# Attention main loop and epilogue of the fast kernel rescheduled from half-pair steps to whole head pairs, with matching buffer counts

A Trainium2 kernel in Tile, reviewed for correctness before it was run.

## The reference

~~~python
import numpy as np
import jax
import jax.numpy as jnp
def _softmax(x, axis=-1):
    return jax.nn.softmax(x, axis=axis)
def _gelu(x):
    return jax.nn.gelu(x, approximate=True)
def _silu(x):
    return jax.nn.silu(x)
def _sigmoid(x):
    return jax.nn.sigmoid(x)
def _layernorm(x, axis=-1, eps=1e-5):
    m = jnp.mean(x, axis=axis, keepdims=True)
    v = jnp.var(x, axis=axis, keepdims=True)
    return (x - m) / jnp.sqrt(v + eps)
def _scatter_add(tgt, idx, src, axis=0):
    return tgt.at[idx].add(src)
def _segment_sum(src, seg, n):
    return jax.ops.segment_sum(src, seg, n)
kernel_name = 'mk_adj_resnorm_d2_adj_512_b98d68'
def setup_inputs(seed: int = 0):
    np.random.seed(seed)
    _w = jnp.asarray
    def _rec_inputs():
        import jax
        import jax.numpy as jnp
        _gk = jax.random.key(seed)
        x = -0.0002928 + 1 * jax.random.normal(jax.random.fold_in(_gk, 1), (32, 512, 512), jnp.float32)
        _a = jax.random.bernoulli(jax.random.fold_in(_gk, 2), 0.0625, (512, 512))
        _a = jnp.logical_or(_a, jnp.swapaxes(_a, -1, -2))
        _a = jnp.logical_or(_a, jnp.eye(512, dtype=bool))
        _af = _a.astype(jnp.float32)
        adj = _af
        return x, adj
    x, adj = _rec_inputs()
    def _L0_gnn_setup():
        import jax, jax.numpy as jnp
        import numpy as np
        B, N, D = (4, 2048, 512)
        H, HD = (8, 64)
        key = jax.random.key(seed)
        ks = jax.random.split(key, 6)
        x = jax.random.normal(ks[0], (B, N, D), dtype=jnp.float32)
        adj = (jax.random.uniform(ks[1], (N, N)) < 0.1).astype(jnp.float32)
        adj = jnp.maximum(adj, jnp.eye(N, dtype=jnp.float32))
        s = 0.02
        Wq = jax.random.normal(ks[2], (D, H * HD), dtype=jnp.float32) * s
        Wk = jax.random.normal(ks[3], (D, H * HD), dtype=jnp.float32) * s
        Wv = jax.random.normal(ks[4], (D, H * HD), dtype=jnp.float32) * s
        bq = jnp.zeros((H * HD,), dtype=jnp.float32)
        bk = jnp.zeros((H * HD,), dtype=jnp.float32)
        bv = jnp.zeros((H * HD,), dtype=jnp.float32)
        return {'x': x, 'adj': adj, 'Wq': Wq, 'bq': bq, 'Wk': Wk, 'bk': bk, 'Wv': Wv, 'bv': bv}
    _L0_gnn_all = _L0_gnn_setup()
    _L0_gnn_in = {k: v for k, v in _L0_gnn_all.items() if k in ('Wq', 'bq', 'Wk', 'bk', 'Wv', 'bv', )}
    del _L0_gnn_all
    def _L1_gnn_setup():
        import jax, jax.numpy as jnp
        import numpy as np
        B, N, D, O = (8, 4096, 512, 512)
        key = jax.random.key(seed)
        k1, k2, k3, k4 = jax.random.split(key, 4)
        x = jax.random.normal(k1, (B, N, D), dtype=jnp.float32)
        adj = jax.random.uniform(k2, (N, N), dtype=jnp.float32)
        weight = jax.random.normal(k3, (D, O), dtype=jnp.float32) * 0.02
        bias = jax.random.normal(k4, (O,), dtype=jnp.float32) * 0.02
        return {'x': x, 'adj': adj, 'weight': weight, 'bias': bias}
    _L1_gnn_all = _L1_gnn_setup()
    _L1_gnn_in = {k: v for k, v in _L1_gnn_all.items() if k in ('weight', 'bias', )}
    del _L1_gnn_all
    return {
        "x": x,
        "adj": adj,
        "L0_gnn_Wq": _L0_gnn_in["Wq"],
        "L0_gnn_bq": _L0_gnn_in["bq"],
        "L0_gnn_Wk": _L0_gnn_in["Wk"],
        "L0_gnn_bk": _L0_gnn_in["bk"],
        "L0_gnn_Wv": _L0_gnn_in["Wv"],
        "L0_gnn_bv": _L0_gnn_in["bv"],
        "L1_gnn_weight": _L1_gnn_in["weight"],
        "L1_gnn_bias": _L1_gnn_in["bias"],
    }
def reference(x, adj, L0_gnn_Wq, L0_gnn_bq, L0_gnn_Wk, L0_gnn_bk, L0_gnn_Wv, L0_gnn_bv, L1_gnn_weight, L1_gnn_bias):
    import jax
    import jax.numpy as jnp
    def _L0_gnn_ref(x, adj, Wq, bq, Wk, bk, Wv, bv):
        import jax, jax.numpy as jnp
        import numpy as np
        B, N, D = (4, 2048, 512)
        H, HD = (8, 64)
        b, n, _ = x.shape
        q = (x @ Wq + bq).reshape(b, n, H, HD)
        k = (x @ Wk + bk).reshape(b, n, H, HD)
        v = (x @ Wv + bv).reshape(b, n, H, HD)
        scores = jnp.einsum('bihd,bjhd->bhij', q, k) / jnp.sqrt(jnp.float32(HD))
        mask = jnp.where(adj == 0, jnp.float32(-1000000000.0), jnp.float32(0.0))
        scores = scores + mask[None, None, :, :]
        weights = jax.nn.softmax(scores, axis=-1)
        out = jnp.einsum('bhij,bjhd->bihd', weights, v)
        return out.reshape(b, n, H * HD)
    def _L1_gnn_ref(x, adj, weight, bias):
        import jax, jax.numpy as jnp
        import numpy as np
        B, N, D, O = (8, 4096, 512, 512)
        y = jnp.einsum('nm,bmd->bnd', adj, x)
        out = jnp.einsum('bnd,do->bno', y, weight) + bias
        return out
    x = _layernorm(x + _L0_gnn_ref(x, adj, L0_gnn_Wq, L0_gnn_bq, L0_gnn_Wk, L0_gnn_bk, L0_gnn_Wv, L0_gnn_bv), axis=-1)
    x = _layernorm(x + _L1_gnn_ref(x, adj, L1_gnn_weight, L1_gnn_bias), axis=-1)
    return x
~~~

## The kernel before

This version passed the check below.

~~~python
from contextlib import ExitStack
import concourse.bass as bass
import concourse.tile as tile
from concourse import mybir
from concourse.masks import make_identity
from concourse._compat import with_exitstack
FP = mybir.dt.float32
FR = mybir.dt.float32r
I32 = mybir.dt.int32
U8 = mybir.dt.uint8
AF = mybir.ActivationFunctionType
ALU = mybir.AluOpType
AX = mybir.AxisListType
EPS = 1e-5
NEG = -1.0e9
P = 128
HD = 64
GROUP = 4
BOUND = 1.0e20
def load_row(nc, pool, v, name):
    t = pool.tile([P, v.shape[0]], FP, name=name)
    nc.sync.dma_start(t, bass.AP(tensor=v.tensor, offset=v.offset, ap=[[0, P], [1, v.shape[0]]]))
    return t
def load_col(nc, pool, v, name):
    t = pool.tile([P, v.shape[0] // P], FP, name=name)
    nc.sync.dma_start(t, v.rearrange("(c p) -> p c", p=P))
    return t
def load_weight(pool, w, name, queue):
    t = pool.tile([P, w.shape[0] // P, w.shape[1]], FP, name=name)
    queue.dma_start(t, w.rearrange("(c p) f -> p c f", p=P))
    return t
@with_exitstack
def general_kernel(ctx: ExitStack, tc, x, adj, Wq, bq, Wk, bk, Wv, bv, W1, b1, out):
    nc = tc.nc
    B, N, D = x.shape
    H = Wq.shape[1] // HD
    NB, DB = N // P, D // P
    root = float(HD) ** 0.5
    consts = ctx.enter_context(tc.tile_pool(name="g_consts", bufs=1))
    work = ctx.enter_context(tc.tile_pool(name="g_work", bufs=1))
    psum = ctx.enter_context(tc.tile_pool(name="g_psum", bufs=1, space=bass.MemoryType.PSUM))
    ident = consts.tile([P, P], FP, name="g_ident")
    make_identity(nc, ident)
    eps = consts.tile([P, 1], FP, name="g_eps")
    nc.gpsimd.memset(eps, EPS)
    wq = load_weight(consts, Wq, "g_wq", nc.scalar)
    wk = load_weight(consts, Wk, "g_wk", nc.sync)
    wv = load_weight(consts, Wv, "g_wv", nc.scalar)
    w1 = load_weight(consts, W1, "g_w1", nc.scalar)
    bq_c = load_col(nc, consts, bq, "g_bq")
    bk_c = load_col(nc, consts, bk, "g_bk")
    bv_r = load_row(nc, consts, bv, "g_bv")
    b1_r = load_row(nc, consts, b1, "g_b1")
    adj_s = consts.tile([P, NB, N], FP, name="g_adj")
    nc.sync.dma_start(adj_s, adj.rearrange("(c p) m -> p c m", p=P))
    mask = consts.tile([P, NB, N], FP, name="g_mask")
    nc.vector.tensor_scalar(mask, adj_s, 0.0, NEG * root, op0=ALU.is_equal, op1=ALU.mult)
    def transpose(dst, src):
        for c in range(NB):
            pt = psum.tile([P, NB, P], FP, name="g_pt")
            for m in range(NB):
                nc.tensor.transpose(pt[:, m, :], src[:, c, m * P:(m + 1) * P], ident)
            nc.vector.tensor_copy(dst[:, :, c * P:(c + 1) * P], pt)
    def product(dst, left, right, bias=None, col=None):
        for r in range(NB):
            pm = psum.tile([P, N], FP, name="g_pm")
            for d in range(DB):
                nc.tensor.matmul(pm, left[:, d, r * P:(r + 1) * P], right[:, d, :],
                                 start=(d == 0), stop=(d == DB - 1))
            if bias is not None:
                nc.vector.tensor_add(dst[:, r, :], pm, bias)
            elif col is not None:
                nc.vector.tensor_scalar(dst[:, r, :], pm, col[:, r:r + 1], None, op0=ALU.add)
            else:
                nc.vector.tensor_copy(dst[:, r, :], pm)
    def norm(rows):
        stat = work.tile([P, NB, 2], FP, name="g_stat")
        for c in range(NB):
            st = work.tile([P, nc.vector.BN_STATS_DIM], FP, name="g_bnst")
            nc.vector.bn_stats(st, rows[:, c, :])
            nc.vector.bn_aggr(stat[:, c, :], st)
        rstd = work.tile([P, NB], FP, name="g_rstd")
        nc.scalar.activation(rstd, stat[:, :, 1], AF.Sqrt, bias=eps)
        nc.vector.reciprocal(rstd, rstd)
        for c in range(NB):
            nc.vector.tensor_scalar(rows[:, c, :], rows[:, c, :], stat[:, c, 0:1], rstd[:, c:c + 1],
                                    op0=ALU.subtract, op1=ALU.mult)
    adjT = consts.tile([P, NB, N], FP, name="g_adjT")
    transpose(adjT, adj_s)
    with tc.For_i(0, B, 1) as b:
        rows = work.tile([P, NB, D], FP, name="g_x")
        nc.sync.dma_start(rows, x[bass.ds(b, 1)].rearrange("o (c p) d -> p (o c) d", p=P))
        flip = work.tile([P, NB, N], FP, name="g_flip")
        transpose(flip, rows)
        q = work.tile([P, NB, N], FP, name="g_q")
        k = work.tile([P, NB, N], FP, name="g_k")
        v = work.tile([P, NB, D], FP, name="g_v")
        product(q, wq, flip, col=bq_c)
        product(k, wk, flip, col=bk_c)
        product(v, flip, wv, bias=bv_r)
        for c in range(NB):
            for h in range(H):
                lanes, hp = slice((h % 2) * HD, (h % 2 + 1) * HD), h // 2
                ps = psum.tile([P, N], FP, name="g_ps")
                nc.tensor.matmul(ps, q[lanes, hp, c * P:(c + 1) * P], k[lanes, hp, :], start=True, stop=True)
                neg = work.tile([P, N], FP, name="g_neg")
                nmax = work.tile([P, 1], FP, name="g_nmax")
                total = work.tile([P, 1], FP, name="g_sum")
                nc.vector.tensor_tensor_reduce(neg, ps, mask[:, c, :], scale=-1.0 / root, scalar=3.0e38,
                                               op0=ALU.add, op1=ALU.min, accum_out=nmax)
                e = work.tile([P, 1, N], FP, name="g_e")
                nc.scalar.activation(e[:, 0, :], neg, AF.Exp, bias=nmax, scale=-1.0, accum_out=total)
                pt = psum.tile([P, NB, P], FP, name="g_pt")
                for j in range(NB):
                    nc.tensor.transpose(pt[:, j, :], e[:, 0, j * P:(j + 1) * P], ident)
                et = work.tile([P, NB, P], FP, name="g_et")
                nc.vector.tensor_copy(et, pt)
                po = psum.tile([P, HD], FP, name="g_po")
                for j in range(NB):
                    nc.tensor.matmul(po, et[:, j, :], v[:, j, h * HD:(h + 1) * HD],
                                     start=(j == 0), stop=(j == NB - 1))
                nc.vector.reciprocal(total, total)
                att = work.tile([P, HD], FP, name="g_att")
                nc.vector.tensor_scalar(att, po, total, None, op0=ALU.mult)
                row = rows[:, c, h * HD:(h + 1) * HD]
                nc.vector.tensor_add(row, row, att)
        norm(rows)
        y = work.tile([P, NB, N], FP, name="g_flip")
        product(y, rows, adjT)
        for c in range(NB):
            nc.vector.tensor_add(rows[:, c, :], rows[:, c, :], b1_r)
        z = work.tile([P, NB, D], FP, name="g_v")
        product(z, y, w1)
        nc.vector.tensor_add(rows, rows, z)
        norm(rows)
        nc.sync.dma_start(out[bass.ds(b, 1)].rearrange("o (c p) d -> p (o c) d", p=P), rows)
def gnn_resnorm_kernel(tc, *args):
    nc = tc.nc
    with tc.tile_pool(name="verdict", bufs=1) as keep:
        verdict = keep.tile([1, 1], I32, name="verdict")
        fast_kernel(tc, verdict, *args)
        amiss = nc.values_load(verdict[0:1, 0:1], min_val=0, max_val=1,
                               skip_runtime_bounds_check_because="it is a comparison's result, 0 or 1")
        with tc.If(amiss > 0):
            general_kernel(tc, *args)
@with_exitstack
def fast_kernel(ctx: ExitStack, tc, verdict, x, adj, Wq, bq, Wk, bk, Wv, bv, W1, b1, out):
    nc = tc.nc
    B, N, D = x.shape
    H = Wq.shape[1] // HD
    HP = H // 2
    NB = N // P
    DB = D // P
    assert N == 512 and D == 512 and H * HD == D
    root = float(HD) ** 0.5
    consts = ctx.enter_context(tc.tile_pool(name="consts", bufs=1))
    work = ctx.enter_context(tc.tile_pool(name="work", bufs=2))
    psum = ctx.enter_context(tc.tile_pool(name="psum", bufs=1, space=bass.MemoryType.PSUM))
    ctx.enter_context(tc.manual_schedule())
    def bank(*shape):
        return psum.tile([P, *shape], FP, name="bank", tag="bank", bufs=3)
    X = {}
    def load(b, by_block=False):
        X[b] = work.tile([P, NB, D], FP, name="xs", bufs=4)
        if by_block:
            for c in range(NB):
                nc.sync.dma_start(X[b][:, c, :], x[b, c * P:(c + 1) * P, :])
        else:
            nc.sync.dma_start(X[b], x[b].rearrange("(c p) d -> p c d", p=P))
    load(0, by_block=True)
    wq = load_weight(consts, Wq, "wq", nc.sync)
    wk = load_weight(consts, Wk, "wk", nc.sync)
    bq_c = load_col(nc, consts, bq, "bq_c")
    bk_c = load_col(nc, consts, bk, "bk_c")
    adj_s = work.tile([P, NB, N], FP, name="yT", bufs=1)
    nc.sync.dma_start(adj_s, adj.rearrange("(c p) m -> p c m", p=P))
    wv = load_weight(consts, Wv, "wv", nc.sync)
    bv_r = load_row(nc, consts, bv, "bv_r")
    for b in range(1, min(3, B)):
        load(b)
    w1 = load_weight(consts, W1, "w1", nc.sync)
    b1_r = load_row(nc, consts, b1, "b1_r")
    ident = consts.tile([P, P], FP, name="ident")
    make_identity(nc, ident)
    ones = consts.tile([P, P // GROUP], FP, name="ones")
    nc.gpsimd.memset(ones, 1.0)
    eps = consts.tile([P, 1], FP, name="eps")
    nc.gpsimd.memset(eps, EPS)
    sums = consts.tile([P, B * (H // GROUP)], FP, name="sums")
    inverses = consts.tile([P, NB, GROUP], FP, name="inverses")
    nc.gpsimd.memset(inverses, 0.0)
    adjT = consts.tile([P, NB, N], FR, name="adjT")
    inexact = consts.tile([P, NB], FP, name="inexact")
    edge = consts.tile([P, NB, N], U8, name="edge")
    def adjacency(c):
        pt = bank(NB, P)
        for m in range(NB):
            nc.tensor.transpose(pt[:, m, :], adj_s[:, c, m * P:(m + 1) * P], ident)
        block = adjT[:, :, c * P:(c + 1) * P]
        nc.vector.tensor_copy(block, pt)
        cut = work.tile([P, NB, P], FP, name="attT", bufs=3)
        nc.vector.tensor_tensor(cut, pt, block.bitcast(FP), op=ALU.not_equal)
        nc.vector.tensor_reduce(inexact[:, c:c + 1], cut, axis=AX.XY, op=ALU.add)
        nc.vector.tensor_scalar(edge[:, :, c * P:(c + 1) * P], pt, 0.0, None, op0=ALU.not_equal)
    XT, QT, KT, V = {}, {}, {}, {}
    def x_transpose(b, c):
        if c == 0:
            XT[b] = work.tile([P, DB, N], FP, name="xT", bufs=1)
        pt = bank(DB, P)
        for d in range(DB):
            nc.tensor.transpose(pt[:, d, :], X[b][:, c, d * P:(d + 1) * P], ident)
        nc.scalar.activation(XT[b][:, :, c * P:(c + 1) * P], pt, AF.Copy)
    def project_qk(b, hp, which):
        w, bias, store, name = (wq, bq_c, QT, "qT") if which == 0 else (wk, bk_c, KT, "kT")
        if hp == 0:
            store[b] = work.tile([P, HP, N], FP, name=name)
        pm = bank(N)
        for d in range(DB):
            nc.tensor.matmul(pm, w[:, d, hp * P:(hp + 1) * P], XT[b][:, d, :],
                             start=(d == 0), stop=(d == DB - 1))
        if which == 0:
            nc.scalar.activation(store[b][:, hp, :], pm, AF.Identity, bias=bias[:, hp:hp + 1])
        else:
            nc.vector.tensor_scalar(store[b][:, hp, :], pm, bias[:, hp:hp + 1], None, op0=ALU.add)
    def project_v(b, c):
        if c == 0:
            V[b] = work.tile([P, NB, D], FP, name="v")
        pm = bank(D)
        for d in range(DB):
            nc.tensor.matmul(pm, XT[b][:, d, c * P:(c + 1) * P], wv[:, d, :],
                             start=(d == 0), stop=(d == DB - 1))
        nc.vector.tensor_add(V[b][:, c, :], pm, bv_r)
    def flips(b):
        return [(x_transpose, b, c) for c in range(NB)] if b < B else []
    def projections(b):
        if b >= B:
            return []
        units = [(project_qk, b, hp, w) for hp in range(HP) for w in range(2)]
        return units + [(project_v, b, c) for c in range(NB)]
    STAT, HIGH, LOW = {}, {}, {}
    def statistics(b, which, c):
        if b + which not in STAT:
            STAT[b + which] = work.tile([P, 2 * NB, 2], FP, name="stat", bufs=3)
        st = work.tile([P, nc.vector.BN_STATS_DIM], FP, name="bnst")
        nc.vector.bn_stats(st, X[b][:, c, :])
        nc.vector.bn_aggr(STAT[b + which][:, which * NB + c, :], st)
    def normalise(t, slots):
        lo, hi = slots[0], slots[-1] + 1
        rstd = work.tile([P, 2 * NB], FP, name="rstd")
        nc.scalar.activation(rstd[:, lo:hi], STAT[t][:, lo:hi, 1], AF.Sqrt, bias=eps)
        nc.vector.reciprocal(rstd[:, lo:hi], rstd[:, lo:hi])
        for slot in slots:
            row = X[t - slot // NB][:, slot % NB, :]
            nc.vector.tensor_scalar(row, row, STAT[t][:, slot, 0:1], rstd[:, slot:slot + 1],
                                    op0=ALU.subtract, op1=ALU.mult)
    def split(b):
        high = HIGH[b] = work.tile([P, NB, D], FR, name="high", bufs=1)
        low = LOW[b] = work.tile([P, NB, D], FR, name="low", bufs=1)
        nc.scalar.activation(high, X[b], AF.Copy)
        nc.vector.tensor_sub(low, X[b], high.bitcast(FP))
    def store(b, blocks=None):
        for c in blocks or ():
            nc.sync.dma_start(out[b, c * P:(c + 1) * P, :], X[b][:, c, :])
        if blocks is None:
            nc.sync.dma_start(out[b].rearrange("(c p) d -> p c d", p=P), X[b])
    YT = {}
    def aggregate(b, d):
        if d == 0:
            YT[b] = work.tile([P, DB, N], FP, name="yT", bufs=1)
        pm = bank(N)
        for part in (LOW[b], HIGH[b]):
            for m in range(NB):
                nc.tensor.matmul(pm, part[:, m, d * P:(d + 1) * P], adjT[:, m, :],
                                 start=(part is LOW[b] and m == 0), stop=(part is HIGH[b] and m == NB - 1))
        nc.scalar.activation(YT[b][:, d, :], pm, AF.Copy)
        if d == DB - 1:
            for c in range(NB):
                nc.gpsimd.tensor_add(X[b][:, c, :], X[b][:, c, :], b1_r)
    def convolve(b, c):
        pm = bank(D)
        for d in range(DB):
            nc.tensor.matmul(pm, YT[b][:, d, c * P:(c + 1) * P], w1[:, d, :],
                             start=(d == 0), stop=(d == DB - 1))
        nc.vector.tensor_add(X[b][:, c, :], pm, X[b][:, c, :])
        statistics(b, 1, c)
    def aggregation(b):
        return [(aggregate, b, d) for d in range(DB)] if b >= 0 else []
    def convolution(b):
        return [(convolve, b, c) for c in range(NB)] if b >= 0 else []
    E, ES, PO, AT, TOTAL, INVERSE = {}, {}, {}, {}, {}, {}
    def scores(b, hp, half):
        for j in (2 * half, 2 * half + 1):
            ps = psum.tile([P, 2, N], FP, name="ps", bufs=2)
            for s in range(2):
                lanes = slice(s * HD, (s + 1) * HD)
                nc.tensor.matmul(ps[:, s, :], KT[b][lanes, hp, j * P:(j + 1) * P], QT[b][lanes, hp, :],
                                 start=True, stop=True)
            e = E[b, hp, j] = work.tile([P, 2, N], FP, name="e", bufs=6)
            nc.scalar.activation(e, ps, AF.Exp, scale=1.0 / root)
            nc.vector.tensor_mul(e, e, edge[:, j, None, :].to_broadcast([P, 2, N]))
            if j == 1:
                ES[b, hp] = work.tile([P, 2, N], FP, name="es", bufs=3)
                nc.gpsimd.tensor_add(ES[b, hp], E[b, hp, 0], e)
            elif j > 1:
                nc.gpsimd.tensor_add(ES[b, hp], ES[b, hp], e)
    def attend(b, hp, half):
        if half == 0:
            PO[b, hp] = psum.tile([P, N], FP, name="po", bufs=1)
        po = PO[b, hp]
        for j in (2 * half, 2 * half + 1):
            e = E.pop((b, hp, j))
            for s in range(2):
                h = 2 * hp + s
                nc.tensor.matmul(po[s * HD:(s + 1) * HD, :], V[b][:, j, h * HD:(h + 1) * HD], e[:, s, :],
                                 start=(j == 0), stop=(j == NB - 1))
        if half == 1:
            AT[b, hp] = work.tile([P, N], FP, name="attT", bufs=3)
            nc.scalar.activation(AT[b, hp], po, AF.Copy)
    def add_up(b, g):
        width = P // GROUP
        pm = bank(N)
        for h in range(GROUP):
            es = ES[b, (g * GROUP + h) // 2][:, h % 2, :]
            nc.tensor.matmul(pm[h * width:(h + 1) * width, :], ones, es, start=True, stop=True,
                             tile_position=(0, h * width))
        for hp in range(g * GROUP // 2, (g + 1) * GROUP // 2):
            ES.pop((b, hp))
        total = TOTAL[b, g] = work.tile([P, N], FP, name="total", bufs=1)
        at = b * (H // GROUP) + g
        nc.scalar.activation(total, pm, AF.Copy, accum_out=sums[:, at:at + 1])
    def invert(b, g):
        total = TOTAL.pop((b, g))
        pt = bank(NB, GROUP, P // GROUP)
        for c in range(NB):
            nc.tensor.transpose(pt[:, c, :, :], total[:, c * P:(c + 1) * P], ident)
        inverse = INVERSE[b, g] = work.tile([P, NB, GROUP], FP, name="inverse")
        nc.vector.reciprocal(inverse, pt[:, :, :, 0])
        nc.gpsimd.tensor_add(inverses, inverses, inverse)
    def residual(b, hp):
        at = AT.pop((b, hp))
        pt = bank(NB, 2, HD)
        for c in range(NB):
            nc.tensor.transpose(pt[:, c, :, :], at[:, c * P:(c + 1) * P], ident)
        first = 2 * hp % GROUP
        inverse = INVERSE[b, 2 * hp // GROUP][:, :, first:first + 2]
        nc.vector.tensor_mul(pt, pt, inverse[:, :, :, None].to_broadcast([P, NB, 2, HD]))
        cols = X[b][:, :, hp * P:(hp + 1) * P]
        nc.vector.tensor_add(cols, pt.rearrange("p c s d -> p c (s d)"), cols)
        if hp == HP - 1:
            for c in range(NB):
                statistics(b, 0, c)
    def judge():
        seen = consts.tile([P, 3], FP, name="seen")
        nc.vector.tensor_reduce(seen[:, 0:1], sums, axis=AX.X, op=ALU.add)
        nc.vector.tensor_reduce(seen[:, 1:2], inverses, axis=AX.XY, op=ALU.add)
        nc.vector.tensor_reduce(seen[:, 2:3], inexact, axis=AX.X, op=ALU.add)
        well = consts.tile([P, 3], FP, name="well")
        nc.vector.tensor_scalar(well[:, 0:2], seen[:, 0:2], BOUND, None, op0=ALU.is_le)
        nc.vector.tensor_scalar(well[:, 2:3], seen[:, 2:3], 0.0, None, op0=ALU.is_equal)
        nc.vector.tensor_mul(well[:, 0:1], well[:, 0:1], well[:, 1:2])
        nc.vector.tensor_mul(well[:, 0:1], well[:, 0:1], well[:, 2:3])
        pm = bank(N)
        nc.tensor.matmul(pm[0:1, 0:1], well[:, 0:1], ones[:, 0:1], start=True, stop=True)
        nc.vector.tensor_scalar(verdict, pm[0:1, 0:1], P - 0.5, None, op0=ALU.is_lt)
    def run(units):
        for unit in units:
            unit[0](*unit[1:])
    first = projections(0)
    run(flips(0) + first[:4])
    for c in range(NB):
        adjacency(c)
        run(first[4 + 2 * c:6 + 2 * c])
    run(flips(1))
    per_batch = 2 * HP
    steps = [(b, hp, half) for b in range(B) for hp in range(HP) for half in range(2)]
    scores(*steps[0])
    for i, (b, hp, half) in enumerate(steps):
        at = i % per_batch
        last = b == B - 1
        if at == 0:
            units = [(u, 1.0) for u in projections(b + 1)]
            gather, turn = aggregation(b - 1), flips(b + 2)
            for k in range(NB):
                units += [(u, 0.6) for u in gather[k:k + 1]] + [(u, 0.15) for u in turn[k:k + 1]]
            if not last:
                units += [(u, 1.0) for u in convolution(b - 1)]
            begin = 2.0 if last else 0.0
            share = sum(w for _, w in units) / (per_batch - begin)
            done = 0.0
        if at == 3 and b > 0 and b + 2 < B:
            load(b + 2)
        def work_until(part):
            nonlocal done
            while units and done < share * (at + part - begin) - 0.01:
                unit, w = units.pop(0)
                run([unit])
                done += w
        group = (b, hp // 2 - 1) if hp >= 2 else (b - 1, H // GROUP - 1)
        ended = hp % 2 == 0 and group[0] >= 0
        if i + 1 < len(steps):
            scores(*steps[i + 1])
        work_until(0.4)
        attend(b, hp, half)
        if ended and half == 0:
            add_up(*group)
        if ended and half == 1:
            residual(group[0], 2 * group[1])
        work_until(1.0)
        if ended and half == 0:
            invert(*group)
        if ended and half == 1:
            residual(group[0], 2 * group[1] + 1)
            if group[1] > 0:
                t = group[0]
                normalise(t, range(2 * NB if t > 0 else NB))
                split(t)
                if t > 0:
                    store(t - 1)
    t = B - 1
    rest = convolution(t - 1)
    add_up(t, 1)
    run(rest[:2])
    invert(t, 1)
    residual(t, 2)
    residual(t, 3)
    run(rest[2:])
    normalise(t, range(NB))
    split(t)
    if t > 0:
        normalise(t, range(NB, 2 * NB))
        store(t - 1)
    judge()
    run(aggregation(t))
    for c in range(NB):
        convolve(t, c)
        normalise(t + 1, [NB + c])
        store(t, [c])
_INS = ["x", "adj", "L0_gnn_Wq", "L0_gnn_bq", "L0_gnn_Wk", "L0_gnn_bk", "L0_gnn_Wv", "L0_gnn_bv",
        "L1_gnn_weight", "L1_gnn_bias"]
def kernel(**inputs):
    import numpy as np
    import concourse.bacc as bacc
    from concourse.bass_utils import run_bass_kernel_spmd
    nc = bacc.Bacc("TRN2", target_bir_lowering=False, num_devices=1)
    arrays, args = {}, []
    for name in _INS:
        a = np.ascontiguousarray(inputs[name])
        arrays[f"in_{name}_dram"] = a
        args.append(nc.dram_tensor(f"in_{name}_dram", a.shape, mybir.dt.from_np(a.dtype), kind="ExternalInput").ap())
    shape = arrays["in_x_dram"].shape
    args.append(nc.dram_tensor("out_dram", shape, FP, kind="ExternalOutput").ap())
    with tile.TileContext(nc) as tc:
        gnn_resnorm_kernel(tc, *args)
    r = run_bass_kernel_spmd(nc, [arrays], core_ids=[0])
    return r.results[0]["out_dram"]
~~~

## The change

The fast path now walks over whole head pairs. Each trip computes half of the next pair's scores, runs the current pair's attention product as one unbroken accumulation, then computes the other half. Row sums, inversion and both residual updates of a group finish in the trip that ends the group, so each batch is normalised and split at its own end instead of inside the next batch. Attention outputs therefore live for less time, and their tag drops from three buffers to two. Background units (projections, aggregation, transposes, convolution) are paced by a new share formula and flushed at the end of each batch.

~~~diff
--- before.py
+++ after.py
@@ -197,9 +197,9 @@
         for m in range(NB):
             nc.tensor.transpose(pt[:, m, :], adj_s[:, c, m * P:(m + 1) * P], ident)
         block = adjT[:, :, c * P:(c + 1) * P]
         nc.vector.tensor_copy(block, pt)
-        cut = work.tile([P, NB, P], FP, name="attT", bufs=3)
+        cut = work.tile([P, NB, P], FP, name="attT")
         nc.vector.tensor_tensor(cut, pt, block.bitcast(FP), op=ALU.not_equal)
         nc.vector.tensor_reduce(inexact[:, c:c + 1], cut, axis=AX.XY, op=ALU.add)
         nc.vector.tensor_scalar(edge[:, :, c * P:(c + 1) * P], pt, 0.0, None, op0=ALU.not_equal)
     XT, QT, KT, V = {}, {}, {}, {}
@@ -286,9 +286,9 @@
     def aggregation(b):
         return [(aggregate, b, d) for d in range(DB)] if b >= 0 else []
     def convolution(b):
         return [(convolve, b, c) for c in range(NB)] if b >= 0 else []
-    E, ES, PO, AT, TOTAL, INVERSE = {}, {}, {}, {}, {}, {}
+    E, ES, AT, TOTAL, INVERSE = {}, {}, {}, {}, {}
     def scores(b, hp, half):
         for j in (2 * half, 2 * half + 1):
             ps = psum.tile([P, 2, N], FP, name="ps", bufs=2)
             for s in range(2):
@@ -302,21 +302,18 @@
                 ES[b, hp] = work.tile([P, 2, N], FP, name="es", bufs=3)
                 nc.gpsimd.tensor_add(ES[b, hp], E[b, hp, 0], e)
             elif j > 1:
                 nc.gpsimd.tensor_add(ES[b, hp], ES[b, hp], e)
-    def attend(b, hp, half):
-        if half == 0:
-            PO[b, hp] = psum.tile([P, N], FP, name="po", bufs=1)
-        po = PO[b, hp]
-        for j in (2 * half, 2 * half + 1):
+    def attend(b, hp):
+        po = psum.tile([P, N], FP, name="po", bufs=1)
+        for j in range(NB):
             e = E.pop((b, hp, j))
             for s in range(2):
                 h = 2 * hp + s
                 nc.tensor.matmul(po[s * HD:(s + 1) * HD, :], V[b][:, j, h * HD:(h + 1) * HD], e[:, s, :],
                                  start=(j == 0), stop=(j == NB - 1))
-        if half == 1:
-            AT[b, hp] = work.tile([P, N], FP, name="attT", bufs=3)
-            nc.scalar.activation(AT[b, hp], po, AF.Copy)
+        AT[b, hp] = work.tile([P, N], FP, name="attT")
+        nc.scalar.activation(AT[b, hp], po, AF.Copy)
     def add_up(b, g):
         width = P // GROUP
         pm = bank(N)
         for h in range(GROUP):
@@ -369,69 +366,70 @@
     run(flips(0) + first[:4])
     for c in range(NB):
         adjacency(c)
         run(first[4 + 2 * c:6 + 2 * c])
+    pairs = [(b, hp) for b in range(B) for hp in range(HP)]
+    scores(*pairs[0], 0)
     run(flips(1))
-    per_batch = 2 * HP
-    steps = [(b, hp, half) for b in range(B) for hp in range(HP) for half in range(2)]
-    scores(*steps[0])
-    for i, (b, hp, half) in enumerate(steps):
-        at = i % per_batch
-        last = b == B - 1
-        if at == 0:
+    scores(*pairs[0], 1)
+    for i, (b, hp) in enumerate(pairs):
+        if hp == 0:
             units = [(u, 1.0) for u in projections(b + 1)]
             gather, turn = aggregation(b - 1), flips(b + 2)
             for k in range(NB):
                 units += [(u, 0.6) for u in gather[k:k + 1]] + [(u, 0.15) for u in turn[k:k + 1]]
-            if not last:
+            if b < B - 1:
                 units += [(u, 1.0) for u in convolution(b - 1)]
-            begin = 2.0 if last else 0.0
-            share = sum(w for _, w in units) / (per_batch - begin)
+            share = sum(w for _, w in units) / (HP if b < B - 1 else HP - 1)
             done = 0.0
-        if at == 3 and b > 0 and b + 2 < B:
+        if hp == 1 and b > 0 and b + 2 < B:
             load(b + 2)
         def work_until(part):
             nonlocal done
-            while units and done < share * (at + part - begin) - 0.01:
+            begin = share * hp + (0.25 if hp % 2 else 0.0)
+            end = share * (hp + 1) + (0.0 if hp % 2 else 0.25)
+            while units and done < begin + (end - begin) * part - 0.3:
                 unit, w = units.pop(0)
                 run([unit])
                 done += w
-        group = (b, hp // 2 - 1) if hp >= 2 else (b - 1, H // GROUP - 1)
-        ended = hp % 2 == 0 and group[0] >= 0
-        if i + 1 < len(steps):
-            scores(*steps[i + 1])
-        work_until(0.4)
-        attend(b, hp, half)
-        if ended and half == 0:
-            add_up(*group)
-        if ended and half == 1:
-            residual(group[0], 2 * group[1])
+        after = pairs[i + 1] if i + 1 < len(pairs) else None
+        if after:
+            scores(*after, 0)
+        attend(b, hp)
+        if hp % 2:
+            add_up(b, hp // 2)
+        if after:
+            scores(*after, 1)
+        else:
+            break
+        if hp % 2:
+            work_until(0.35)
+            invert(b, hp // 2)
+            work_until(0.6)
+            residual(b, hp - 1)
+            residual(b, hp)
         work_until(1.0)
-        if ended and half == 0:
-            invert(*group)
-        if ended and half == 1:
-            residual(group[0], 2 * group[1] + 1)
-            if group[1] > 0:
-                t = group[0]
-                normalise(t, range(2 * NB if t > 0 else NB))
-                split(t)
-                if t > 0:
-                    store(t - 1)
+        if hp == HP - 1:
+            run([u for u, _ in units])
+            normalise(b, range(2 * NB if b > 0 else NB))
+            split(b)
+            if b > 0:
+                store(b - 1)
+    run([u for u, _ in units])
     t = B - 1
     rest = convolution(t - 1)
-    add_up(t, 1)
     run(rest[:2])
     invert(t, 1)
     residual(t, 2)
     residual(t, 3)
-    run(rest[2:])
     normalise(t, range(NB))
     split(t)
+    run(rest[2:])
     if t > 0:
         normalise(t, range(NB, 2 * NB))
         store(t - 1)
+    run(aggregation(t))
     judge()
-    run(aggregation(t))
     for c in range(NB):
         convolve(t, c)
         normalise(t + 1, [NB + c])
         store(t, [c])
~~~

## The check

The check is the build for the chip, then a run in the instruction-level simulator with its race detector on. The run must end, and the outputs must be finite and agree with the reference within bounds. The ways it can end:

A. it passes
B. a data race: two accesses to the same memory (SBUF, PSUM or DRAM) that nothing orders, a PSUM bank conflict among them
C. a semaphore race: a wait that different increments can meet, or an increment or clear that is not ordered with a wait and can change what the wait sees
D. deadlock or hang: instructions wait on each other for ever, whether the build finds the cycle, the simulator stops, or the run times out
E. NaN or inf turns up in an output or on the way
F. wrong values: finite, but they differ from the reference by more than the check allows
G. a read of memory that was never written or still holds another tile's data, or an access out of bounds
H. the build refuses the kernel: no space, an operand or instruction that the hardware rules do not allow, or a check of the builder such as low-precision accumulation
I. the chip stops the program with an error

## The review, before the run

The schedule is manual, so code order decides both dependences and slot turnover. The main danger is a tile still used after the tile that takes its slot is first written. Next comes a unit that runs before its input exists.

**`e`, 6 slots.** Entering a trip, the current pair holds 4 tiles. `scores(*after, 0)` makes 6. `attend(b, hp)` reads and pops 4, and only then does `scores(*after, 1)` write 2 more. The peak is exactly 6, and the seventh tile waits only on earlier instructions.

**`es`, 3 slots.** On an odd trip, hp-1, hp and the next pair's tile are live, which makes 3. `add_up(b, hp // 2)` consumes two before the next trip's `scores(*after, 0)` writes another. The second halves of both summed pairs were issued in earlier trips, so the sums are complete.

**`attT`, now 2 slots.** The four `cut` tiles are each finished inside `adjacency`. `AT[b, hp-1]` and `AT[b, hp]` are both consumed by the two `residual` calls of the odd trip, before the next `attend`. On the final trip the `break` leaves two live, and the epilogue consumes them without allocating another. Both call sites use the same count.

**`total` (1) and `inverse` (2).** Each group opens and closes in one odd trip. The last `add_up` precedes the `break`, and `invert(t, 1)` follows in the epilogue. Its removal from the epilogue is therefore matched.

**PSUM.** `bank` 3, `ps` 2×2 and `po` 1 make 8 banks. `po` is filled and evacuated in one call. Its two 64-partition halves cover disjoint quadrants, so one `start` does not clear the other's bits (the Trainium skill, "PSUM — Partial Sum Buffer").

**Projections before scores.** `scores` for `(b+1, 0)` first runs at hp = 3. The first batch has weight 12.6, share 3.15, so hp = 0 alone runs 4 units, which covers Q and K of pair 0. Later pairs and `V[b+1]` are needed only after `run([u for u, _ in units])`.

**`xT`, 1 slot.** All 12 projections precede the flips in `units`. At startup `first[4 + 2 * c:6 + 2 * c]` finishes projections(0) before `flips(1)`.

**`xs`, 4 slots.** `load(b + 2)` at hp = 1 takes the slot of X[b-2], whose store is issued at the end of batch b-1. For middle batches the share is 19/4 = 4.75. About 10 units are done by the end of hp = 1, so the flips of X[b+2] come after its load.

**`high`, `low`, `yT`, 1 slot each.** `aggregation(b - 1)` and `convolution(b - 1)` are flushed before `split(b)`. In the last batch the weight is 2.4 and the share 0.8. Two, one and one units run in hp 0, 1 and 2, so aggregation ends before the epilogue. `run(rest[2:])` reads YT[t-1] after `split(t)`, which does not touch it, and before `aggregation(t)` rewrites it.

**Statistics.** `normalise(b, range(2 * NB))` needs slots 0–3 from `residual(b, 3)` and 4–7 from `convolve(b-1, c)`. Both are complete. Batch 0 reads only slots 0–3. The epilogue reads 0–3 first and 4–7 after `rest[2:]`.

**Flush.** `units` is not emptied by the flush but is replaced at the next hp = 0. The last batch breaks before the in-loop flush, so no unit runs twice and X is not added to twice.

**Judge.** `sums`, `inverses` and `inexact` are complete before the moved `judge()`. Scalar and matrix arithmetic is unchanged.

**Names.** `PO`, `last`, `steps` and `group` have no remaining uses. `begin` is local to `work_until`, and `nonlocal done` still binds.

The place that deserves the least trust is the `e` ring, which has no spare slot, followed by the epilogue order. Both close. Cross-engine waits follow a single code order that is a valid order of all dependences, so no cycle appears.

A 93%, B 1%, C 1%, D 2%, E 0.5%, F 1%, G 0.5%, H 0.5%, I 0.5%.

Forecast: A.

## The result

The version passed the check. It also gave the right result on a Trainium2 chip.

## An earlier try

An earlier version of this change read memory that it had not written, or went out of bounds:

~~~text
RuntimeError: Attempt to read data for sbuf tensor xT_607 (id: 77) accessed memory that's potentially conflicting with
  - xT_266 (line 208, id: 38)
~~~

From that version to this one:

~~~diff
--- before.py
+++ after.py
@@ -379,14 +379,14 @@
                 units += [(u, 0.6) for u in gather[k:k + 1]] + [(u, 0.15) for u in turn[k:k + 1]]
             if b < B - 1:
                 units += [(u, 1.0) for u in convolution(b - 1)]
-            whole = sum(w for _, w in units)
+            share = sum(w for _, w in units) / (HP if b < B - 1 else HP - 1)
             done = 0.0
         if hp == 1 and b > 0 and b + 2 < B:
             load(b + 2)
         def work_until(part):
             nonlocal done
-            begin = whole * hp / HP + (0.25 if hp % 2 else 0.0)
-            end = whole * (hp + 1) / HP + (0.0 if hp % 2 else 0.25)
+            begin = share * hp + (0.25 if hp % 2 else 0.0)
+            end = share * (hp + 1) + (0.0 if hp % 2 else 0.25)
             while units and done < begin + (end - begin) * part - 0.3:
                 unit, w = units.pop(0)
                 run([unit])
@@ -409,10 +409,12 @@
             residual(b, hp)
         work_until(1.0)
         if hp == HP - 1:
+            run([u for u, _ in units])
             normalise(b, range(2 * NB if b > 0 else NB))
             split(b)
             if b > 0:
                 store(b - 1)
+    run([u for u, _ in units])
     t = B - 1
     rest = convolution(t - 1)
     run(rest[:2])
~~~

## Which parts matter

Each of these was run through the same check:

- the change without its part at lines 201 to 201 (from `cut = work.tile([P, NB, P], FP, name="attT", bufs=3)`) of the kernel before: was refused by the build ("AssertionError: In a pool, same tags must have the same bufs, align_bytes and offset, but bufs 2 != 3 or align_bytes 32 != 32 or offset None != None for attT /   line 451, in kernel: gnn_resnorm_kernel(tc, *args) /   line 141, in gnn_resnorm_kernel: fast_kernel(tc, verdict, *args)")

## Why

Much of the slot reuse and data hand-over in this change depends on which units are issued and when. The earlier try shows one place where that went wrong.

**Leftover background units (decided by the earlier try).** In batch 0, `units` holds 12 projections of weight 1.0 and then four `flips(2)` of weight 0.15. Aggregation and convolution are empty, so the sum is 12.6. At hp = 3, `work_until(1.0)` stops once `done` reaches about 12.6 - 0.3 = 12.3. The first flip brings `done` to 12.15 and the second to about 12.3, so at least the last flip is left over.

In the earlier try the next hp = 0 replaced `units`, and those flips were lost. `project_qk` in batch 1 then read an `XT[2]` with at least one column block that nobody had written, in a one-slot tag. That fits the message, which names two `xT` tiles: "accessed memory that's potentially conflicting with". The batch-0 thresholds are the same in both versions, because `share` times 4 is the whole. By this count the cure is `run([u for u, _ in units])` at `hp == HP - 1`.

From batch 1 on, each non-final list ends in convolutions of weight 1.0, which is more than 0.3, so none is left. Batch 0 alone has a light tail.

**The last batch.** It leaves by `break` at hp = 3, so only three trips pace the work. With the old `whole * hp / HP`, the bound at hp = 2 is 1.8 + 0.25 - 0.3 = 1.75. Three aggregations give 1.8, so the fourth would be lost, along with the `b1_r` addition that it triggers. With division by `HP - 1` the share is 0.8, the bound at hp = 2 is 2.35, and all four run. The flush after the loop then finds an empty list. By this count either repair suffices for the last batch; neither was run alone.

**`attT`, two slots.** Both attention outputs of a group are consumed by `residual(b, hp - 1)` and `residual(b, hp)` in the odd trip, before the next `attend`; the last group's are consumed in the epilogue, with no `attend` after them. If both residuals of a group were put off past the next pair's `attend`, as in the old schedule, a third tile would be needed before a slot was free (not run). The count must also be the same at every site of the tag. Leaving `cut` at `bufs=3` was refused with "same tags must have the same bufs".

**`e`, six slots.** `scores(*after, 0)` raises the live tiles from 4 to 6. `attend(b, hp)` takes 4 away, and `scores(*after, 1)` adds 2. With both halves of the scores before `attend`, 8 tiles would want 6 slots (not run).

**`po`, one bank.** The two heads write partitions 0–63 and 64–127. The Trainium skill, "PSUM — Partial Sum Buffer", says groups in different quadrants of one bank are independent, so their interleaved accumulations do not clear each other.

**X reuse.** `store(b - 1)` ends batch b, and `load(b + 2)` at hp = 1 comes later in code than the store of X[b-2]. The flips of X[b+2] stand after 12 projections. In middle batches only 10 units are done by the end of hp = 1, so the load is issued first.

**Not settled.** No run isolates the moved `judge()`, the epilogue order, the new positions of `add_up` and `invert`, or each of the two flushes. Nothing shown says whether the new schedule is faster.

## On a chip

The result states that this version also gave the right result on a Trainium2 chip, so the chip question is closed for that run. Nothing shown covers speed, or the untouched `general_kernel` branch, which runs only when `amiss > 0`.

## The review in hindsight

The forecast was right. The decisive step was following each ring through a trip and counting units against the pacing bound. The review worked out "Two, one and one units run in hp 0, 1 and 2" for the last batch, and it relied on `run([u for u, _ in units])` for the pairs after the first.

There is one real gap. For `xT` the review argued only from order: "All 12 projections precede the flips in `units`." The earlier try had that same order and still read an `xT` tile that was not wholly written. What closes this place is completeness, meaning that every flip runs before its tile is read.

Computing the batch-0 bound at hp = 3, 12.6 - 0.3 = 12.3, against flips of weight 0.15 would have shown that at least one flip remains, and that the flush is necessary there. The review credits the flush under other headings but does not show this.

Its place of least trust, the `e` ring and then the epilogue order, was also not where the earlier try broke. That was the pacing.

The remark that both `attT` sites use the same count was to the point, since the run with one site left at three was refused.

## What to carry to other kernels

When a software schedule spreads a list of units over trips by weight, check that every unit in the list has run before the list is replaced. Where the last bound is the total less 0.3, one or two units of weight 0.15 can be stranded at the tail, although a unit of weight 1.0 there is not. Count the first and last batches separately, since their lists and numbers of pacing trips differ. When the buffer count of a tag is changed, change every tile of that tag in the pool.
